# A change to a kernel

A Trainium2 kernel in raw Bass. Each change is traced through the code before it is run; then its result is given, and at the end why.

## The inputs

From the reference program:

~~~python
kernel_name = 'mk_seq_postln_d1_jaxref_r2_9bd3cb'
~~~

The reference program's inputs, by name, type and shape:

~~~text
L0_attn_x: float32 [4, 2048, 512]
L0_attn_band_importance: float32 [1, 1024]
L0_attn_Wq: float32 [512, 512]
L0_attn_bq: float32 [512]
L0_attn_Wk: float32 [512, 512]
L0_attn_bk: float32 [512]
L0_attn_Wv: float32 [512, 512]
L0_attn_bv: float32 [512]
L0_attn_Wo: float32 [512, 512]
L0_attn_bo: float32 [512]
L0_attn_gamma: float32 [512]
L0_attn_beta: float32 [512]
L0_ffn_weight: float32 [512, 512]
~~~

## The kernel

This version passes the check below. Parts that the changes do not touch are left out, as marked.

~~~python
from contextlib import ExitStack
import numpy as np
import concourse.bass as bass
from concourse import mybir
ALU = mybir.AluOpType
ACT = mybir.ActivationFunctionType
AX = mybir.AxisListType
F32 = mybir.dt.float32
F32R = mybir.dt.float32r
BF16 = mybir.dt.bfloat16
P = 128
NB, L, D = 4, 2048, 512
NH, HD = 16, 32
LBAND = 1024
TOPK = 3
HG = 4
NG = NH // HG
NS = NB * NG
IC = D // P
QB = 512
NQB = L // QB
NKC = L // P
UNITS = HG * (QB // P) * NQB
SCALE = 1.0 / float(np.sqrt(HD))
LN_EPS = 1e-5
MASKED = -2.0 ** 80
MAGIC = 1.5 * 2.0 ** 23
RMASK, RM0, RSTACK, RALL = 96, 97, 97, 99
PAD, FOUND = -5.0, -7.0
NSTK = 3 * 16
POOL_CHUNKS = [0, 1, 2, 4, 5, 7, 8, 10, 11]
NADD = len(POOL_CHUNKS) - 1
ADD_OF = {c: max(i - 1, 0) for i, c in enumerate(POOL_CHUNKS)}
PE_FIRST = next(c for c in range(NKC) if c not in POOL_CHUNKS)
FIRST_UNITS = 2
TPG = 4
NGRP = L // P // TPG
C_DVE = 65
def unit_steps():
    places = [(c, i) for c in range(FIRST_UNITS, NKC) for i in (0, 1, 1, 2, 2, 3) if i < 3 or c not in POOL_CHUNKS]
    steps = {}
    for u in range(UNITS):
        steps.setdefault(places[u * len(places) // UNITS], []).append(u)
    return steps
def wait_alone(eng, sem, value, passed):
    eng.wait_ge(sem, value)
    eng.sem_inc(passed, 1)
def build(nc, x, xT, wT, bqkv, woT, w_ffn, band, gamma, beta, bo, had, out):
    units_at = unit_steps()
    ctxT = nc.dram_tensor("ctxT_dram", (NS, P, L), F32, kind="Internal").ap()
    with ExitStack() as ctx:
        def sb(name, shape, dt=F32):
            return ctx.enter_context(nc.sbuf_tensor(name, shape, dt))
        def sem(name):
            return ctx.enter_context(nc.semaphore(name))
# ... lines 56 to 59 left out
        prob = sb("prob", [P, 3, HG, QB])
# ... lines 61 to 65 left out
        bias = sb("bias", [P, 3 * NG])
        hi = sb("hi", [P, 2, QB], F32R)
        lo = sb("lo", [P, 2, QB], F32R)
# ... lines 69 to 73 left out
        ident = sb("ident", [P, P])
        identb = sb("identb", [P, P], BF16)
        ones = sb("ones", [P, P])
        hadm = sb("hadm", [P, P])
        ternT = sb("ternT", [P, IC, D], BF16)
        wscale = sb("wscale", [P, D])
        small = sb("small", [P, 64])
        band_buf = vst[0:1].rearrange("p a c d -> p (a c d)")[:, 0:2 * (LBAND + 8)].rearrange("p (a n) -> p a n", a=2)
        stats = sb("stats", [P, TPG, 6])
        mv = sb("mv", [P, TPG, 2])
        lnv = sb("lnv", [P, TPG, 4])
        qsc = sb("qsc", [P, TPG, 4])
        rows = prob[:].rearrange("p a b c -> p (a b) c")
        tA = [rows[:, 3 * t, :] for t in range(4)]
        tB = [rows[:, 3 * t + 1, :] for t in range(4)]
        tC = [rows[:, 3 * t + 2, :] for t in range(4)]
        wo_sb = vst[:, 1].rearrange("p c d -> p (c d)").rearrange("p (g n) -> p g n", g=IC)
        gam, bet, bob = acc[:, 0, :], acc[:, 1, :], acc[:, 2, :]
        ps_s = ctx.enter_context(nc.psum_tensor("ps_s", [P, HG, QB], F32))
        ps_o = ctx.enter_context(nc.psum_tensor("ps_o", [P, QB], F32))
        ps_z = ctx.enter_context(nc.psum_tensor("ps_z", [P, QB], F32))
        ps_m = ctx.enter_context(nc.psum_tensor("ps_m", [P, 2, QB], F32))
        bank2 = [ps_o[:, :], ps_z[:, :], ps_m[:, 0, :], ps_m[:, 1, :]]
# ... lines 97 to 105 left out
        passed = sem("passed")
# ... lines 107 to 118 left out
        c_st = sem("c_st")
# ... lines 120 to 150 left out
        c_xb = sem("c_xb")
        c_xg = sem("c_xg")
        c_wo = sem("c_wo")
        c_ve = sem("c_ve")
        c_sd = sem("c_sd")
        c_n1 = sem("c_n1")
        c_ng = sem("c_ng")
        c_x1 = sem("c_x1")
        c_w = sem("c_w")
        c_ws = sem("c_ws")
        c_wt = sem("c_wt")
        c_wtc = sem("c_wtc")
        c_h = sem("c_h")
        c_q1 = sem("c_q1")
        c_q = sem("c_q")
        c_qt = sem("c_qt")
        c_qtc = sem("c_qtc")
        c_ffn = sem("c_ffn")
        c_o = sem("c_o")
        c_dve = sem("c_dve")
        k_stk = [sem("k_stk0"), sem("k_stk1")]
        xk_ld = [sem("xk_ld0"), sem("xk_ld1")]
        c_ld = [sem(f"c_ld{t}") for t in range(TPG)]
        block = ctx.enter_context(nc.Block())
        @block.sync
        def _(sp):
# ... lines 177 to 179 left out
            def load_w(dst, which, stage):
                g = stage & (NG - 1)
                return sp.dma_start(dst, wT[which].rearrange("(c p) n -> p c n", p=P)[:, :, bass.ds(g * P, P)])
# ... lines 183 to 213 left out
            def tokens(b):
                sp.wait_ge(pv, (b + 1) * (NG * NQB * NKC))
                sp.wait_ge(cst, (b + 1) * (NG * NQB * 16))
                sp.dma_start(wo_sb, woT.rearrange("(g p) n -> p g n", p=P)).then_inc(c_par, 16)
                sp.dma_start(gam, gamma.partition_broadcast(P)).then_inc(c_par, 16)
                sp.dma_start(bet, beta.partition_broadcast(P)).then_inc(c_par, 16)
                sp.dma_start(bob, bo.partition_broadcast(P)).then_inc(c_par, 16)
                with sp.Fori(0, NGRP) as gi:
                    grp = b * NGRP + gi
                    for t in range(TPG):
                        tok = gi * (TPG * P) + t * P
                        sp.dma_start(tC[t].rearrange("p (g n) -> p g n", g=NG),
                                     ctxT.rearrange("s p l -> p s l")[:, bass.ds(b * NG, NG), bass.ds(tok, P)])\
                            .then_inc(c_ld[t], 16)
                        sp.dma_start(tA[t], x[bass.ds(b * L + tok, P), :]).then_inc(c_ld[t], 16)
                    for t in range(TPG):
                        sp.wait_ge(c_o, grp * TPG + t + 1)
                        sp.dma_start(out[bass.ds(b * L + gi * (TPG * P) + t * P, P), :], tA[t]).then_inc(c_st, 16)
                    wait_alone(sp, c_st, (grp + 1) * (TPG * 16), passed)
            sp.dma_start(rows[0:1, 8:10, :], band.rearrange("a (b n) -> a b n", b=2)).then_inc(band_ld, 16)
            sp.dma_start(rows[:, 0:4, :], w_ffn.rearrange("(c p) n -> p c n", p=P)).then_inc(wf_ld, 16)
            load_w(wkv[:, 0], 1, 0).then_inc(wkv_ld, 16)
            load_w(wkv[:, 1], 2, 0).then_inc(wkv_ld, 16)
            load_w(wq[:], 0, 0).then_inc(wq_ld, 16)
            sp.dma_start(bias[:], bqkv).then_inc(bias_ld, 16)
            load_x(xk[:, 0], 0, 0).then_inc(xk_ld[0], 16)
            load_x(xk[:, 1], 0, 1).then_inc(xk_ld[1], 16)
# ... lines 241 to 273 left out
        def _(pe):
# ... lines 275 to 324 left out
            def attend(n, f, stage, par, j):
                pe.wait_ge(mcp, f)
                queries(f, stage + 1)
                pe.wait_ge(q_cur, (n + 1) * 48)
                scores(0, 0, par, j)
                scores(0, 1, par, j)
                for c in range(NKC):
                    for p in range(2):
                        pe.wait_ge(ex, n * (2 * NKC) + 2 * c + p + 1)
                        if c < NKC - 1:
                            scores(c + 1, p, par, j)
                        for u in units_at.get((c, p), ()):
                            unit(u, f, stage + 1, 1 - par)
                    if c == 0:
                        pe.wait_ge(q_lo, f + 1)
                    for h in range(HG):
                        mm = nc.tensor.matmul(ps_o[HD * h:HD * h + HD, :], vst[:, par, c, HD * h:HD * h + HD],
                                              prob[:, c % 3, h, :], start=c == 0, stop=c == NKC - 1)
                    if c in POOL_CHUNKS:
                        mm.then_inc(pv, 1)
                    for u in units_at.get((c, 2), ()):
                        unit(u, f, stage + 1, 1 - par)
                    if c not in POOL_CHUNKS:
                        column_sums(prob[:, c % 3], c == PE_FIRST, False).then_inc(pv, 1)
                    for u in units_at.get((c, 3), ()):
                        unit(u, f, stage + 1, 1 - par)
                pe.wait_ge(padd, (n + 1) * NADD)
                column_sums(acc, False, True).then_inc(zdone, 1)
                maxima_to_rows(f)
            def tokens(b):
                pe.wait_ge(c_par, (b + 1) * 64)
                pe.wait_ge(cnorm, (b + 1) * (NG * NQB))
                wait_alone(pe, mcp, (b + 1) * (NG * NQB) + NQB, passed)
                with pe.Fori(0, NGRP) as gi:
                    grp = b * NGRP + gi
                    for t in range(TPG):
                        pe.wait_ge(c_ld[t], (grp + 1) * 32)
                        for g in range(NG):
                            mm = nc.tensor.matmul(ps_s[:, t, :], tC[t][:, g * P:(g + 1) * P], wo_sb[:, g, :],
                                                  start=g == 0, stop=g == NG - 1)
                        mm.then_inc(c_wo, 1)
                    for t in range(TPG):
                        pe.wait_ge(c_w, grp * TPG + t + 1)
                        for c in range(IC):
                            mm = nc.tensor.transpose(bank2[t][:, c * P:(c + 1) * P], tC[t][:, c * P:(c + 1) * P], ident[:])
                        mm.then_inc(c_wt, 1)
                    for t in range(TPG):
                        pe.wait_ge(c_wtc, grp * TPG + t + 1)
                        for c in range(IC):
                            mm = nc.tensor.matmul(ps_s[:, t, c * P:(c + 1) * P], tA[t][:, c * P:(c + 1) * P], hadm[:],
                                                  start=True, stop=True)
                        mm.then_inc(c_h, 1)
                    for t in range(TPG):
                        pe.wait_ge(c_q, grp * TPG + t + 1)
                        for c in range(IC):
                            mm = nc.tensor.transpose(bank2[t].bitcast(BF16)[:, c * P:(c + 1) * P],
                                                     tA[t].bitcast(BF16)[:, c * P:(c + 1) * P], identb[:])
                        mm.then_inc(c_qt, 1)
                    for t in range(TPG):
                        pe.wait_ge(c_qtc, grp * TPG + t + 1)
                        for c in range(IC):
                            mm = nc.tensor.matmul(ps_s[:, t, :], tC[t].bitcast(BF16)[:, c * P:(c + 1) * P], ternT[:, c, :],
                                                  start=c == 0, stop=c == IC - 1)
                        mm.then_inc(c_ffn, 1)
# ... lines 389 to 406 left out
            with pe.Fori(0, NB) as b:
# ... lines 408 to 415 left out
                wait_alone(pe, c_st, (b + 1) * (NGRP * TPG * 16), passed)
        @block.scalar
        def _(act):
            def bias_of(which, stage):
                return bias[:, bass.ds((stage & (NG - 1)) + which * NG, 1)]
# ... lines 421 to 433 left out
            def maxima_rows(f):
                act.wait_ge(mtr, f + 1)
                nc.scalar.activation(mrow[:], ps_m[0:2 * HG * NQB, 0, 0:P], ACT.Copy).then_inc(mcp, 1)
            def attend(n, f, stage):
                queries(f, stage + 1)
                for c in range(NKC):
                    for p in range(2):
                        act.wait_ge(sc, n * (2 * NKC) + 2 * c + p + 1)
                        if c >= 3 and p == 0:
                            act.wait_ge(pv, n * NKC + c - 2)
                            if c - 3 in POOL_CHUNKS:
                                act.wait_ge(padd, n * NADD + ADD_OF[c - 3] + 1)
                        nc.scalar.activation(prob[:, c % 3, 2 * p:2 * p + 2, :], ps_s[:, 2 * p:2 * p + 2, :],
                                             ACT.Exp, scale=SCALE).then_inc(ex, 1)
                maxima_rows(f)
            def tokens(b):
                with act.Fori(0, NGRP) as gi:
                    grp = b * NGRP + gi
                    for k in range(2):
                        act.wait_ge(c_ve, grp * 3 + k + 1)
                        nc.scalar.activation(lnv[:, :, 1], lnv[:, :, 0], ACT.Sqrt).then_inc(c_sd, 1)
                    for t in range(TPG):
                        act.wait_ge(c_wt, grp * TPG + t + 1)
                        nc.scalar.activation(tA[t], bank2[t], ACT.Copy).then_inc(c_wtc, 1)
                    for t in range(TPG):
                        act.wait_ge(c_q1, grp * TPG + t + 1)
                        act.wait_ge(c_h, grp * TPG + t + 1)
                        nc.scalar.activation(tA[t].bitcast(BF16)[:, 0:D], tC[t], ACT.Copy, bias=-MAGIC).then_inc(c_q, 1)
                    for t in range(TPG):
                        act.wait_ge(c_qt, grp * TPG + t + 1)
                        act.wait_ge(c_q, grp * TPG + t + 1)
                        nc.scalar.activation(tC[t].bitcast(BF16)[:, 0:D], bank2[t].bitcast(BF16)[:, 0:D],
                                             ACT.Copy).then_inc(c_qtc, 1)
                    act.wait_ge(c_ve, grp * 3 + 3)
                    nc.scalar.activation(lnv[:, :, 1], lnv[:, :, 0], ACT.Sqrt).then_inc(c_sd, 1)
            act.wait_ge(band_mx, 1)
            nc.scalar.activation(band_e, band_row, ACT.Exp, bias=band_s[:, 0:1], accum_out=band_s[:, 1:2]).then_inc(band_ex, 1)
            act.wait_ge(bias_ld, 16)
            keys(0, 0)
            with act.Fori(0, NQB) as j:
                queries(j, 0)
                maxima_rows(j)
            with act.Fori(0, NB) as b:
# ... lines 477 to 484 left out
                wait_alone(act, c_st, (b + 1) * (NGRP * TPG * 16), passed)
        @block.vector
        def _(dve):
            def bias_of(which, stage):
                return bias[:, bass.ds((stage & (NG - 1)) + which * NG, 1)]
# ... lines 490 to 501 left out
            def maxima(f):
                for u in range(UNITS):
                    dve.wait_ge(msc, f * UNITS + u + 1)
                    m, kb = divmod(u, NQB)
                    nc.vector.tensor_reduce(umax[:, m, kb:kb + 1], ps_m[:, u % 2, :], AX.X, ALU.max).then_inc(mred, 1)
                dve.wait_ge(mred, (f + 1) * UNITS)
                nc.vector.tensor_reduce(negm[:], umax[:], AX.X, ALU.max, negate=True).then_inc(mstep, 1)
                dve.wait_ge(mstep, f * 2 + 1)
                nc.vector.tensor_copy(mhi[:], negm[:]).then_inc(mstep, 1)
                dve.wait_ge(mstep, f * 2 + 2)
                nc.vector.tensor_copy(msplit[:, 0:HG * NQB], mhi[:].bitcast(F32))
                nc.vector.tensor_tensor(msplit[:, HG * NQB:], negm[:], mhi[:].bitcast(F32), ALU.subtract).then_inc(mneg, 1)
            def normalise(n, stage):
                dve.wait_ge(zdone, n + 1)
                nc.vector.reciprocal(acc[:, 0, :], ps_z[:]).then_inc(zinv, 1)
                dve.wait_ge(zinv, n + 1)
                nc.vector.tensor_tensor(acc[:, 1, :], ps_o[:], acc[:, 0, :], ALU.mult).then_inc(cnorm, 1)
                dve.wait_ge(cnorm, n + 1)
                nc.vector.tensor_scalar(acc[:, 2, :], acc[:, 1, :], bias_of(2, stage), None, ALU.add).then_inc(cbias, 1)
            def tokens(b):
                wait_alone(dve, c_par, (b + 1) * 64, passed)
                with dve.Fori(0, NGRP) as gi:
                    grp = b * NGRP + gi
                    steps = [0]
                    def mark(ins):
                        steps[0] += 1
                        ins.then_inc(c_dve, 1)
                        return steps[0]
                    def own(k):
                        dve.wait_ge(c_dve, grp * C_DVE + k)
                    def statistics(t, src):
                        k = mark(nc.vector.bn_stats(stats[:, t, :], src))
                        wait_alone(dve, c_dve, grp * C_DVE + k, passed)
                        return mark(nc.vector.bn_aggr(mv[:, t, :], stats[:, t, :]))
                    def variances(last):
                        own(last)
                        nc.vector.tensor_scalar(lnv[:, :, 0], mv[:, :, 1], LN_EPS, None, ALU.add).then_inc(c_ve, 1)
                    def inverse_roots(k):
                        dve.wait_ge(c_sd, grp * 3 + k)
                        v, s, r, w = (lnv[:, :, i] for i in range(4))
                        own(mark(nc.vector.reciprocal(r, s)))
                        own(mark(nc.vector.tensor_tensor(w, r, r, ALU.mult)))
                        own(mark(nc.vector.tensor_tensor(w, w, v, ALU.mult)))
                        own(mark(nc.vector.tensor_scalar(w, w, -0.5, 1.5, ALU.mult, ALU.add)))
                        own(mark(nc.vector.tensor_tensor(r, r, w, ALU.mult)))
                    def normal(t, buf):
                        return nc.vector.tensor_scalar(buf, buf, mv[:, t, 0:1], lnv[:, t, 2:3], ALU.subtract, ALU.mult)
                    for t in range(TPG):
                        dve.wait_ge(c_wo, grp * TPG + t + 1)
                        dve.wait_ge(c_xb, grp * TPG + t + 1)
                        own(mark(nc.vector.tensor_tensor(tB[t], ps_s[:, t, :], tB[t], ALU.add)))
                        last = statistics(t, tB[t])
                    variances(last)
                    inverse_roots(1)
                    for t in range(TPG):
                        normal(t, tB[t]).then_inc(c_n1, 1)
                    for t in range(TPG):
                        dve.wait_ge(c_ng, grp * TPG + t + 1)
                        own(mark(nc.vector.tensor_tensor(tB[t], tB[t], tA[t], ALU.add)))
                        last = statistics(t, tB[t])
                    variances(last)
                    inverse_roots(2)
                    for t in range(TPG):
                        normal(t, tB[t]).then_inc(c_x1, 1)
                    for t in range(TPG):
                        dve.wait_ge(c_h, grp * TPG + t + 1)
                        last = mark(nc.vector.tensor_reduce(qsc[:, t, 0:1], ps_s[:, t, :], AX.X, ALU.max,
                                                            apply_absolute_value=True))
                    own(last)
                    own(mark(nc.vector.tensor_scalar(qsc[:, :, 1], qsc[:, :, 0], 1e-5, 1.0 / 7.0, ALU.max, ALU.mult)))
                    own(mark(nc.vector.reciprocal(qsc[:, :, 2], qsc[:, :, 1])))
                    for t in range(TPG):
                        own(mark(nc.vector.tensor_scalar(tC[t], ps_s[:, t, :], qsc[:, t, 2:3], 7.0, ALU.mult, ALU.min)))
                        nc.vector.tensor_scalar(tC[t], tC[t], -8.0, MAGIC, ALU.max, ALU.add).then_inc(c_q1, 1)
                    for t in range(TPG):
                        dve.wait_ge(c_ffn, grp * TPG + t + 1)
                        own(mark(nc.vector.scalar_tensor_tensor(out=tA[t], in0=ps_s[:, t, :], scalar=qsc[:, t, 1:2],
                                                                in1=wscale[:], op0=ALU.mult, op1=ALU.mult)))
                        own(mark(nc.vector.tensor_tensor(tA[t], tA[t], tB[t], ALU.add)))
                        last = statistics(t, tA[t])
                    variances(last)
                    inverse_roots(3)
                    for t in range(TPG):
                        normal(t, tA[t]).then_inc(c_o, 1)
                    assert steps[0] == C_DVE, steps[0]
            done = [0]
            def step(ins):
                done[0] += 1
                ins.then_inc(dstep, 1)
                dve.wait_ge(dstep, done[0])
            dve.wait_ge(band_ld, 16)
            nc.vector.tensor_reduce(band_s[:, 0:1], band_row, AX.X, ALU.max, negate=True).then_inc(band_mx, 1)
            step(nc.vector.memset(band_e_pad, PAD))
            dve.wait_ge(band_ex, 1)
# ... lines 596 to 625 left out
            with dve.Fori(0, NB) as b:
# ... lines 627 to 636 left out
                wait_alone(dve, c_st, (b + 1) * (NGRP * TPG * 16), passed)
        @block.gpsimd
        def _(pool):
            def attend(n, stage, j):
                for i in range(NADD):
                    c = POOL_CHUNKS[i + 1]
                    pool.wait_ge(ex, n * (2 * NKC) + 2 * c + 2)
                    if i == 0:
                        a = prob[:, POOL_CHUNKS[0] % 3]
                    else:
                        pool.wait_ge(padd, n * NADD + i)
                        a = acc[:]
                    nc.gpsimd.tensor_tensor(acc[:], a, prob[:, c % 3], ALU.add).then_inc(padd, 1)
                pool.wait_ge(cbias, n + 1)
                nc.gpsimd.dma_start(ctxT[bass.ds(stage, 1), :, bass.ds(j * QB, QB)].rearrange("s p l -> p (s l)"),
                                    acc[:, 2, :]).then_inc(cst, 16)
                wait_alone(pool, cst, (n + 1) * 16, passed)
            def tokens(b):
                wait_alone(pool, c_par, (b + 1) * 64, passed)
                with pool.Fori(0, NGRP) as gi:
                    grp = b * NGRP + gi
                    for t in range(TPG):
                        pool.wait_ge(c_ld[t], (grp + 1) * 32)
                        nc.gpsimd.tensor_tensor(tB[t], tA[t], bob, ALU.add).then_inc(c_xb, 1)
                    for t in range(TPG):
                        pool.wait_ge(c_xb, grp * TPG + t + 1)
                        nc.gpsimd.tensor_tensor(tA[t], tA[t], bet, ALU.add).then_inc(c_xg, 1)
                    for t in range(TPG):
                        pool.wait_ge(c_n1, grp * TPG + t + 1)
                        pool.wait_ge(c_xg, grp * TPG + t + 1)
                        nc.gpsimd.tensor_tensor(tB[t], tB[t], gam, ALU.mult).then_inc(c_ng, 1)
                    for t in range(TPG):
                        pool.wait_ge(c_x1, grp * TPG + t + 1)
                        a, s, o = tB[t], tA[t], tC[t]
                        half = D // 2
                        nc.gpsimd.tensor_tensor(s[:, 0:half], a[:, 0:half], a[:, half:], ALU.add).then_inc(c_ws, 1)
                        nc.gpsimd.tensor_tensor(s[:, half:], a[:, 0:half], a[:, half:], ALU.subtract).then_inc(c_ws, 1)
                        pool.wait_ge(c_ws, (grp * TPG + t + 1) * 3 - 1)
                        sv = s.rearrange("p (a b n) -> p a b n", a=2, b=2)
                        ov = o.rearrange("p (a b n) -> p a b n", a=2, b=2)
                        nc.gpsimd.tensor_tensor(ov[:, :, 0, :], sv[:, :, 0, :], sv[:, :, 1, :], ALU.add).then_inc(c_ws, 1)
                        nc.gpsimd.tensor_tensor(ov[:, :, 1, :], sv[:, :, 0, :], sv[:, :, 1, :], ALU.subtract)\
                            .then_inc(c_w, 1)
            nc.gpsimd.memset(ones[:], 1.0).then_inc(idf, 1)
            pool.wait_ge(idf, 1)
            nc.gpsimd.memset(ident[:], 0.0).then_inc(idf, 1)
            pool.wait_ge(idf, 2)
            nc.gpsimd.affine_select(out=ident[:], in_=ident[:], compare_op=ALU.not_equal, fill=1.0, base=0,
                                    pattern=[[-1, P]], channel_multiplier=1).then_inc(idf, 2)
            pool.wait_ge(idf, 4)
            nc.gpsimd.tensor_copy(identb[:], ident[:]).then_inc(idf, 1)
            pool.wait_ge(idf, 5)
# ... lines 689 to 697 left out
            with pool.Fori(0, NB) as b:
# ... lines 699 to 703 left out
                wait_alone(pool, c_st, (b + 1) * (NGRP * TPG * 16), passed)
def kernel(L0_attn_x, L0_attn_band_importance, L0_attn_Wq, L0_attn_bq, L0_attn_Wk, L0_attn_bk, L0_attn_Wv, L0_attn_bv,
# ... lines 706 to 713 left out
    def interleave(a):
        return a.reshape(-1, NG, HG, HD).transpose(0, 1, 3, 2).reshape(a.shape)
# ... lines 716 to 731 left out
    args = [nc.dram_tensor(k, v.shape, mybir.dt.from_np(v.dtype), kind="ExternalInput").ap() for k, v in arrays.items()]
    out = nc.dram_tensor("out_dram", (NB * L, D), F32, kind="ExternalOutput").ap()
# ... lines 734 to 737 left out
~~~

## The check

Each version is built for the chip and then run in the instruction-level simulator with its race detector on. The run must end, and the outputs must be finite and agree with the reference within bounds. A version can fail by a data race, a semaphore race, a deadlock, NaN or inf, wrong values, a read of memory that it has not written, or a refusal by the build. The simulator fills memory that was never written with NaN and refuses most reads of bytes that still belong to an earlier tile.

## Change 1, to the kernel above

~~~diff
--- before.py
+++ after.py
@@ -32,12 +32,14 @@
 NADD = len(POOL_CHUNKS) - 1
 ADD_OF = {c: max(i - 1, 0) for i, c in enumerate(POOL_CHUNKS)}
 PE_FIRST = next(c for c in range(NKC) if c not in POOL_CHUNKS)
-FIRST_UNITS = 2
-TPG = 4
-NGRP = L // P // TPG
-C_DVE = 65
+FIRST_UNITS = 3
+TPG = 2
+NPAIR = L // P // TPG
+CHAINS = 2 * NPAIR + 1
+D_FIRST, D_BOTH, D_LAST = 22, 36, 19
+D_BATCH = D_FIRST + (NPAIR - 1) * D_BOTH + D_LAST
 def unit_steps():
-    places = [(c, i) for c in range(FIRST_UNITS, NKC) for i in (0, 1, 1, 2, 2, 3) if i < 3 or c not in POOL_CHUNKS]
+    places = [(c, i) for c in range(FIRST_UNITS, NKC) for i in ((0, 1, 2, 2) if c in POOL_CHUNKS else (0, 1, 1, 2, 2, 3))]
     steps = {}
     for u in range(UNITS):
         steps.setdefault(places[u * len(places) // UNITS], []).append(u)
@@ -45,6 +47,13 @@
 def wait_alone(eng, sem, value, passed):
     eng.wait_ge(sem, value)
     eng.sem_inc(passed, 1)
+def pair_steps(eng, step):
+    step(0, 0, True, False)
+    step(1, 1, True, True)
+    with eng.Fori(0, (NPAIR - 2) // 2) as i:
+        for par in range(2):
+            step(i * 2 + (2 + par), par, True, True)
+    step(NPAIR, 0, False, True)
 def build(nc, x, xT, wT, bqkv, woT, w_ffn, band, gamma, beta, bo, had, out):
     units_at = unit_steps()
     ctxT = nc.dram_tensor("ctxT_dram", (NS, P, L), F32, kind="Internal").ap()
@@ -79,21 +88,26 @@
         wscale = sb("wscale", [P, D])
         small = sb("small", [P, 64])
         band_buf = vst[0:1].rearrange("p a c d -> p (a c d)")[:, 0:2 * (LBAND + 8)].rearrange("p (a n) -> p a n", a=2)
-        stats = sb("stats", [P, TPG, 6])
-        mv = sb("mv", [P, TPG, 2])
-        lnv = sb("lnv", [P, TPG, 4])
+        stats = sb("stats", [P, 2 * TPG, 6])
+        mv = sb("mv", [P, 2 * TPG, 2])
+        lnv = sb("lnv", [P, 2 * TPG, 4])
         qsc = sb("qsc", [P, TPG, 4])
         rows = prob[:].rearrange("p a b c -> p (a b) c")
-        tA = [rows[:, 3 * t, :] for t in range(4)]
-        tB = [rows[:, 3 * t + 1, :] for t in range(4)]
-        tC = [rows[:, 3 * t + 2, :] for t in range(4)]
+        tS = [rows[:, t, :] for t in range(2)]
+        tA = [rows[:, 2 + t, :] for t in range(2)]
+        tW = [[rows[:, 4 + 2 * i + t, :] for t in range(2)] for i in range(2)]
+        tR = [[rows[:, 8 + 2 * i + t, :] for t in range(2)] for i in range(2)]
+        tC = [hi[:, t, :].bitcast(F32) for t in range(2)]
+        tX = [lo[:, t, :].bitcast(F32) for t in range(2)]
         wo_sb = vst[:, 1].rearrange("p c d -> p (c d)").rearrange("p (g n) -> p g n", g=IC)
         gam, bet, bob = acc[:, 0, :], acc[:, 1, :], acc[:, 2, :]
         ps_s = ctx.enter_context(nc.psum_tensor("ps_s", [P, HG, QB], F32))
         ps_o = ctx.enter_context(nc.psum_tensor("ps_o", [P, QB], F32))
         ps_z = ctx.enter_context(nc.psum_tensor("ps_z", [P, QB], F32))
         ps_m = ctx.enter_context(nc.psum_tensor("ps_m", [P, 2, QB], F32))
-        bank2 = [ps_o[:, :], ps_z[:, :], ps_m[:, 0, :], ps_m[:, 1, :]]
+        ps_wo = [ps_s[:, t, :] for t in range(2)]
+        ps_h = [ps_s[:, 2 + t, :] for t in range(2)]
+        ps_t = [ps_o[:, :], ps_z[:, :]]
         wf = rows[:, 0:4, :]
         ternb = rows[:, 4:6, :].rearrange("p a n -> p (a n)").bitcast(BF16).rearrange("p (c n) -> p c n", c=IC)
         neg, diag = rows[:, 6, :], rows[:, 7, :]
@@ -170,7 +184,8 @@
         c_dve = sem("c_dve")
         k_stk = [sem("k_stk0"), sem("k_stk1")]
         xk_ld = [sem("xk_ld0"), sem("xk_ld1")]
-        c_ld = [sem(f"c_ld{t}") for t in range(TPG)]
+        c_ldc = [sem(f"c_ldc{t}") for t in range(TPG)]
+        c_ldx = [sem(f"c_ldx{t}") for t in range(TPG)]
         block = ctx.enter_context(nc.Block())
         @block.sync
         def _(sp):
@@ -218,18 +233,36 @@
                 sp.dma_start(gam, gamma.partition_broadcast(P)).then_inc(c_par, 16)
                 sp.dma_start(bet, beta.partition_broadcast(P)).then_inc(c_par, 16)
                 sp.dma_start(bob, bo.partition_broadcast(P)).then_inc(c_par, 16)
-                with sp.Fori(0, NGRP) as gi:
-                    grp = b * NGRP + gi
+                for t in range(2):
+                    sp.wait_ge(k_stk[t], (b * NG + NG + 1) * (2 * NSTK))
+                def load_context(k, t):
+                    sp.dma_start(tC[t].rearrange("p (g n) -> p g n", g=NG),
+                                 ctxT.rearrange("s p l -> p s l")[:, bass.ds(b * NG, NG), bass.ds(k * (TPG * P) + t * P, P)])\
+                        .then_inc(c_ldc[t], 16)
+                def load_rows(k, t):
+                    sp.dma_start(tX[t], x[bass.ds(b * L + k * (TPG * P) + t * P, P), :]).then_inc(c_ldx[t], 16)
+                def load_next(k):
+                    g = b * NPAIR + k
                     for t in range(TPG):
-                        tok = gi * (TPG * P) + t * P
-                        sp.dma_start(tC[t].rearrange("p (g n) -> p g n", g=NG),
-                                     ctxT.rearrange("s p l -> p s l")[:, bass.ds(b * NG, NG), bass.ds(tok, P)])\
-                            .then_inc(c_ld[t], 16)
-                        sp.dma_start(tA[t], x[bass.ds(b * L + tok, P), :]).then_inc(c_ld[t], 16)
+                        sp.wait_ge(c_wo, g * TPG + t + 1)
+                        load_context(k + 1, t)
                     for t in range(TPG):
-                        sp.wait_ge(c_o, grp * TPG + t + 1)
-                        sp.dma_start(out[bass.ds(b * L + gi * (TPG * P) + t * P, P), :], tA[t]).then_inc(c_st, 16)
-                    wait_alone(sp, c_st, (grp + 1) * (TPG * 16), passed)
+                        sp.wait_ge(c_xg, g * TPG + t + 1)
+                        load_rows(k + 1, t)
+                def store(k):
+                    for t in range(TPG):
+                        sp.wait_ge(c_o, (b * NPAIR + k) * TPG + t + 1)
+                        sp.dma_start(out[bass.ds(b * L + k * (TPG * P) + t * P, P), :], tA[t]).then_inc(c_st, 16)
+                for t in range(TPG):
+                    load_context(0, t)
+                    load_rows(0, t)
+                load_next(0)
+                with sp.Fori(0, NPAIR - 2) as i:
+                    load_next(i + 1)
+                    store(i)
+                store(NPAIR - 2)
+                store(NPAIR - 1)
+                wait_alone(sp, c_st, (b + 1) * (NPAIR * TPG * 16), passed)
             sp.dma_start(rows[0:1, 8:10, :], band.rearrange("a (b n) -> a b n", b=2)).then_inc(band_ld, 16)
             sp.dma_start(rows[:, 0:4, :], w_ffn.rearrange("(c p) n -> p c n", p=P)).then_inc(wf_ld, 16)
             load_w(wkv[:, 0], 1, 0).then_inc(wkv_ld, 16)
@@ -355,37 +388,47 @@
                 pe.wait_ge(c_par, (b + 1) * 64)
                 pe.wait_ge(cnorm, (b + 1) * (NG * NQB))
                 wait_alone(pe, mcp, (b + 1) * (NG * NQB) + NQB, passed)
-                with pe.Fori(0, NGRP) as gi:
-                    grp = b * NGRP + gi
-                    for t in range(TPG):
-                        pe.wait_ge(c_ld[t], (grp + 1) * 32)
-                        for g in range(NG):
-                            mm = nc.tensor.matmul(ps_s[:, t, :], tC[t][:, g * P:(g + 1) * P], wo_sb[:, g, :],
-                                                  start=g == 0, stop=g == NG - 1)
+                def step(k, par, head, tail):
+                    g = b * NPAIR + k
+                    w = tW[1 - par]
+                    def output_projection(t):
+                        pe.wait_ge(c_ldc[t], (g + 1) * 16)
+                        if tail:
+                            pe.wait_ge(c_n1, g * TPG)
+                        for h in range(NG):
+                            mm = nc.tensor.matmul(ps_wo[t], tC[t][:, h * P:(h + 1) * P], wo_sb[:, h, :],
+                                                  start=h == 0, stop=h == NG - 1)
                         mm.then_inc(c_wo, 1)
-                    for t in range(TPG):
-                        pe.wait_ge(c_w, grp * TPG + t + 1)
-                        for c in range(IC):
-                            mm = nc.tensor.transpose(bank2[t][:, c * P:(c + 1) * P], tC[t][:, c * P:(c + 1) * P], ident[:])
-                        mm.then_inc(c_wt, 1)
-                    for t in range(TPG):
-                        pe.wait_ge(c_wtc, grp * TPG + t + 1)
-                        for c in range(IC):
-                            mm = nc.tensor.matmul(ps_s[:, t, c * P:(c + 1) * P], tA[t][:, c * P:(c + 1) * P], hadm[:],
-                                                  start=True, stop=True)
-                        mm.then_inc(c_h, 1)
-                    for t in range(TPG):
-                        pe.wait_ge(c_q, grp * TPG + t + 1)
-                        for c in range(IC):
-                            mm = nc.tensor.transpose(bank2[t].bitcast(BF16)[:, c * P:(c + 1) * P],
-                                                     tA[t].bitcast(BF16)[:, c * P:(c + 1) * P], identb[:])
-                        mm.then_inc(c_qt, 1)
-                    for t in range(TPG):
-                        pe.wait_ge(c_qtc, grp * TPG + t + 1)
-                        for c in range(IC):
-                            mm = nc.tensor.matmul(ps_s[:, t, :], tC[t].bitcast(BF16)[:, c * P:(c + 1) * P], ternT[:, c, :],
-                                                  start=c == 0, stop=c == IC - 1)
-                        mm.then_inc(c_ffn, 1)
+                    if head:
+                        output_projection(0)
+                    if tail:
+                        for t in range(TPG):
+                            pe.wait_ge(c_w, (g - 1) * TPG + t + 1)
+                            for c in range(IC):
+                                mm = nc.tensor.transpose(ps_t[t][:, c * P:(c + 1) * P], w[t][:, c * P:(c + 1) * P], ident[:])
+                            mm.then_inc(c_wt, 1)
+                        for t in range(TPG):
+                            pe.wait_ge(c_wtc, (g - 1) * TPG + t + 1)
+                            for c in range(IC):
+                                mm = nc.tensor.matmul(ps_h[t][:, c * P:(c + 1) * P], tA[t][:, c * P:(c + 1) * P], hadm[:],
+                                                      start=True, stop=True)
+                            mm.then_inc(c_h, 1)
+                    if head:
+                        output_projection(1)
+                    if tail:
+                        for t in range(TPG):
+                            pe.wait_ge(c_q, (g - 1) * TPG + t + 1)
+                            for c in range(IC):
+                                mm = nc.tensor.transpose(ps_t[t].bitcast(BF16)[:, c * P:(c + 1) * P],
+                                                         tA[t].bitcast(BF16)[:, c * P:(c + 1) * P], identb[:])
+                            mm.then_inc(c_qt, 1)
+                        for t in range(TPG):
+                            pe.wait_ge(c_qtc, (g - 1) * TPG + t + 1)
+                            for c in range(IC):
+                                mm = nc.tensor.matmul(ps_h[t], w[t].bitcast(BF16)[:, c * P:(c + 1) * P], ternT[:, c, :],
+                                                      start=c == 0, stop=c == IC - 1)
+                            mm.then_inc(c_ffn, 1)
+                pair_steps(pe, step)
             pe.wait_ge(idf, 5)
             pe.wait_ge(tern_ok, 1)
             for c in range(IC):
@@ -413,7 +456,7 @@
                             n = stage * NQB + j
                             attend(n, n + NQB, stage, par, j)
                 tokens(b)
-                wait_alone(pe, c_st, (b + 1) * (NGRP * TPG * 16), passed)
+                wait_alone(pe, c_st, (b + 1) * (NPAIR * TPG * 16), passed)
         @block.scalar
         def _(act):
             def bias_of(which, stage):
@@ -447,25 +490,34 @@
                                              ACT.Exp, scale=SCALE).then_inc(ex, 1)
                 maxima_rows(f)
             def tokens(b):
-                with act.Fori(0, NGRP) as gi:
-                    grp = b * NGRP + gi
-                    for k in range(2):
-                        act.wait_ge(c_ve, grp * 3 + k + 1)
-                        nc.scalar.activation(lnv[:, :, 1], lnv[:, :, 0], ACT.Sqrt).then_inc(c_sd, 1)
-                    for t in range(TPG):
-                        act.wait_ge(c_wt, grp * TPG + t + 1)
-                        nc.scalar.activation(tA[t], bank2[t], ACT.Copy).then_inc(c_wtc, 1)
-                    for t in range(TPG):
-                        act.wait_ge(c_q1, grp * TPG + t + 1)
-                        act.wait_ge(c_h, grp * TPG + t + 1)
-                        nc.scalar.activation(tA[t].bitcast(BF16)[:, 0:D], tC[t], ACT.Copy, bias=-MAGIC).then_inc(c_q, 1)
-                    for t in range(TPG):
-                        act.wait_ge(c_qt, grp * TPG + t + 1)
-                        act.wait_ge(c_q, grp * TPG + t + 1)
-                        nc.scalar.activation(tC[t].bitcast(BF16)[:, 0:D], bank2[t].bitcast(BF16)[:, 0:D],
-                                             ACT.Copy).then_inc(c_qtc, 1)
-                    act.wait_ge(c_ve, grp * 3 + 3)
-                    nc.scalar.activation(lnv[:, :, 1], lnv[:, :, 0], ACT.Sqrt).then_inc(c_sd, 1)
+                def step(k, par, head, tail):
+                    g = b * NPAIR + k
+                    w = tW[1 - par]
+                    former = (g - 1) * TPG
+                    chain = b * CHAINS + k * 2
+                    def roots(number, cols):
+                        act.wait_ge(c_ve, number)
+                        nc.scalar.activation(lnv[:, cols, 1], lnv[:, cols, 0], ACT.Sqrt).then_inc(c_sd, 1)
+                    if tail:
+                        for t in range(TPG):
+                            if not isinstance(k, int) or k > 1:
+                                act.wait_ge(c_st, former * 16)
+                            act.wait_ge(c_wt, former + t + 1)
+                            nc.scalar.activation(tA[t], ps_t[t], ACT.Copy).then_inc(c_wtc, 1)
+                        for t in range(TPG):
+                            act.wait_ge(c_q1, former + t + 1)
+                            act.wait_ge(c_h, former + t + 1)
+                            nc.scalar.activation(tA[t].bitcast(BF16)[:, 0:D], w[t], ACT.Copy, bias=-MAGIC).then_inc(c_q, 1)
+                    if head:
+                        roots(chain + 1, slice(0, TPG))
+                    if tail:
+                        for t in range(TPG):
+                            act.wait_ge(c_qt, former + t + 1)
+                            act.wait_ge(c_q, former + t + 1)
+                            nc.scalar.activation(w[t].bitcast(BF16)[:, 0:D], ps_t[t].bitcast(BF16)[:, 0:D],
+                                                 ACT.Copy).then_inc(c_qtc, 1)
+                    roots(chain + 1 + head, slice(0 if head else TPG, 2 * TPG if tail else TPG))
+                pair_steps(act, step)
             act.wait_ge(band_mx, 1)
             nc.scalar.activation(band_e, band_row, ACT.Exp, bias=band_s[:, 0:1], accum_out=band_s[:, 1:2]).then_inc(band_ex, 1)
             act.wait_ge(bias_ld, 16)
@@ -482,7 +534,7 @@
                             n = stage * NQB + j
                             attend(n, n + NQB, stage)
                 tokens(b)
-                wait_alone(act, c_st, (b + 1) * (NGRP * TPG * 16), passed)
+                wait_alone(act, c_st, (b + 1) * (NPAIR * TPG * 16), passed)
         @block.vector
         def _(dve):
             def bias_of(which, stage):
@@ -520,70 +572,79 @@
                 nc.vector.tensor_scalar(acc[:, 2, :], acc[:, 1, :], bias_of(2, stage), None, ALU.add).then_inc(cbias, 1)
             def tokens(b):
                 wait_alone(dve, c_par, (b + 1) * 64, passed)
-                with dve.Fori(0, NGRP) as gi:
-                    grp = b * NGRP + gi
+                def step(k, par, head, tail):
+                    g = b * NPAIR + k
+                    former = (g - 1) * TPG
+                    r, r0, w0 = tR[par], tR[1 - par], tW[1 - par]
+                    chain = b * CHAINS + k * 2
+                    base = b * D_BATCH + (D_FIRST - D_BOTH + k * D_BOTH if tail else 0)
                     steps = [0]
                     def mark(ins):
                         steps[0] += 1
                         ins.then_inc(c_dve, 1)
                         return steps[0]
                     def own(k):
-                        dve.wait_ge(c_dve, grp * C_DVE + k)
-                    def statistics(t, src):
-                        k = mark(nc.vector.bn_stats(stats[:, t, :], src))
-                        wait_alone(dve, c_dve, grp * C_DVE + k, passed)
-                        return mark(nc.vector.bn_aggr(mv[:, t, :], stats[:, t, :]))
-                    def variances(last):
+                        dve.wait_ge(c_dve, base + k)
+                    def statistics(col, src):
+                        k = mark(nc.vector.bn_stats(stats[:, col, :], src))
+                        wait_alone(dve, c_dve, base + k, passed)
+                        return mark(nc.vector.bn_aggr(mv[:, col, :], stats[:, col, :]))
+                    def inverse_roots(last, number, cols):
                         own(last)
-                        nc.vector.tensor_scalar(lnv[:, :, 0], mv[:, :, 1], LN_EPS, None, ALU.add).then_inc(c_ve, 1)
-                    def inverse_roots(k):
-                        dve.wait_ge(c_sd, grp * 3 + k)
-                        v, s, r, w = (lnv[:, :, i] for i in range(4))
+                        nc.vector.tensor_scalar(lnv[:, cols, 0], mv[:, cols, 1], LN_EPS, None, ALU.add).then_inc(c_ve, 1)
+                        dve.wait_ge(c_sd, number)
+                        v, s, r, w = (lnv[:, cols, i] for i in range(4))
                         own(mark(nc.vector.reciprocal(r, s)))
                         own(mark(nc.vector.tensor_tensor(w, r, r, ALU.mult)))
                         own(mark(nc.vector.tensor_tensor(w, w, v, ALU.mult)))
                         own(mark(nc.vector.tensor_scalar(w, w, -0.5, 1.5, ALU.mult, ALU.add)))
                         own(mark(nc.vector.tensor_tensor(r, r, w, ALU.mult)))
-                    def normal(t, buf):
-                        return nc.vector.tensor_scalar(buf, buf, mv[:, t, 0:1], lnv[:, t, 2:3], ALU.subtract, ALU.mult)
-                    for t in range(TPG):
-                        dve.wait_ge(c_wo, grp * TPG + t + 1)
-                        dve.wait_ge(c_xb, grp * TPG + t + 1)
-                        own(mark(nc.vector.tensor_tensor(tB[t], ps_s[:, t, :], tB[t], ALU.add)))
-                        last = statistics(t, tB[t])
-                    variances(last)
-                    inverse_roots(1)
-                    for t in range(TPG):
-                        normal(t, tB[t]).then_inc(c_n1, 1)
-                    for t in range(TPG):
-                        dve.wait_ge(c_ng, grp * TPG + t + 1)
-                        own(mark(nc.vector.tensor_tensor(tB[t], tB[t], tA[t], ALU.add)))
-                        last = statistics(t, tB[t])
-                    variances(last)
-                    inverse_roots(2)
-                    for t in range(TPG):
-                        normal(t, tB[t]).then_inc(c_x1, 1)
-                    for t in range(TPG):
-                        dve.wait_ge(c_h, grp * TPG + t + 1)
-                        last = mark(nc.vector.tensor_reduce(qsc[:, t, 0:1], ps_s[:, t, :], AX.X, ALU.max,
-                                                            apply_absolute_value=True))
-                    own(last)
-                    own(mark(nc.vector.tensor_scalar(qsc[:, :, 1], qsc[:, :, 0], 1e-5, 1.0 / 7.0, ALU.max, ALU.mult)))
-                    own(mark(nc.vector.reciprocal(qsc[:, :, 2], qsc[:, :, 1])))
-                    for t in range(TPG):
-                        own(mark(nc.vector.tensor_scalar(tC[t], ps_s[:, t, :], qsc[:, t, 2:3], 7.0, ALU.mult, ALU.min)))
-                        nc.vector.tensor_scalar(tC[t], tC[t], -8.0, MAGIC, ALU.max, ALU.add).then_inc(c_q1, 1)
-                    for t in range(TPG):
-                        dve.wait_ge(c_ffn, grp * TPG + t + 1)
-                        own(mark(nc.vector.scalar_tensor_tensor(out=tA[t], in0=ps_s[:, t, :], scalar=qsc[:, t, 1:2],
-                                                                in1=wscale[:], op0=ALU.mult, op1=ALU.mult)))
-                        own(mark(nc.vector.tensor_tensor(tA[t], tA[t], tB[t], ALU.add)))
-                        last = statistics(t, tA[t])
-                    variances(last)
-                    inverse_roots(3)
-                    for t in range(TPG):
-                        normal(t, tA[t]).then_inc(c_o, 1)
-                    assert steps[0] == C_DVE, steps[0]
+                    def normal(col, buf):
+                        return nc.vector.tensor_scalar(buf, buf, mv[:, col, 0:1], lnv[:, col, 2:3], ALU.subtract, ALU.mult)
+                    def attention_sum(t):
+                        dve.wait_ge(c_wo, g * TPG + t + 1)
+                        dve.wait_ge(c_xb, g * TPG + t + 1)
+                        own(mark(nc.vector.tensor_tensor(r[t], ps_wo[t], r[t], ALU.add)))
+                        return statistics(t, r[t])
+                    if head:
+                        attention_sum(0)
+                    if tail:
+                        for t in range(TPG):
+                            dve.wait_ge(c_h, former + t + 1)
+                            last = mark(nc.vector.tensor_reduce(qsc[:, t, 0:1], ps_h[t], AX.X, ALU.max,
+                                                                apply_absolute_value=True))
+                        own(last)
+                        own(mark(nc.vector.tensor_scalar(qsc[:, :, 1], qsc[:, :, 0], 1e-5, 1.0 / 7.0, ALU.max, ALU.mult)))
+                        own(mark(nc.vector.reciprocal(qsc[:, :, 2], qsc[:, :, 1])))
+                        for t in range(TPG):
+                            own(mark(nc.vector.tensor_scalar(w0[t], ps_h[t], qsc[:, t, 2:3], 7.0, ALU.mult, ALU.min)))
+                            nc.vector.tensor_scalar(w0[t], w0[t], -8.0, MAGIC, ALU.max, ALU.add).then_inc(c_q1, 1)
+                    if head:
+                        last = attention_sum(1)
+                        inverse_roots(last, chain + 1, slice(0, TPG))
+                        for t in range(TPG):
+                            normal(t, r[t]).then_inc(c_n1, 1)
+                    if tail:
+                        for t in range(TPG):
+                            dve.wait_ge(c_ffn, former + t + 1)
+                            own(mark(nc.vector.scalar_tensor_tensor(out=tA[t], in0=ps_h[t], scalar=qsc[:, t, 1:2],
+                                                                    in1=wscale[:], op0=ALU.mult, op1=ALU.mult)))
+                            own(mark(nc.vector.tensor_tensor(tA[t], tA[t], r0[t], ALU.add)))
+                            last = statistics(TPG + t, tA[t])
+                    if head:
+                        for t in range(TPG):
+                            dve.wait_ge(c_ng, g * TPG + t + 1)
+                            own(mark(nc.vector.tensor_tensor(r[t], r[t], tS[t], ALU.add)))
+                            last = statistics(t, r[t])
+                    inverse_roots(last, chain + 1 + head, slice(0 if head else TPG, 2 * TPG if tail else TPG))
+                    if head:
+                        for t in range(TPG):
+                            normal(t, r[t]).then_inc(c_x1, 1)
+                    if tail:
+                        for t in range(TPG):
+                            normal(TPG + t, tA[t]).then_inc(c_o, 1)
+                    assert steps[0] == (D_BOTH if head and tail else D_FIRST if head else D_LAST), steps[0]
+                pair_steps(dve, step)
             done = [0]
             def step(ins):
                 done[0] += 1
@@ -634,7 +695,7 @@
                             maxima(n + NQB)
                             normalise(n, stage)
                 tokens(b)
-                wait_alone(dve, c_st, (b + 1) * (NGRP * TPG * 16), passed)
+                wait_alone(dve, c_st, (b + 1) * (NPAIR * TPG * 16), passed)
         @block.gpsimd
         def _(pool):
             def attend(n, stage, j):
@@ -653,30 +714,45 @@
                 wait_alone(pool, cst, (n + 1) * 16, passed)
             def tokens(b):
                 wait_alone(pool, c_par, (b + 1) * 64, passed)
-                with pool.Fori(0, NGRP) as gi:
-                    grp = b * NGRP + gi
+                def add_bias(k, t, par):
+                    pool.wait_ge(c_ldx[t], (b * NPAIR + k + 1) * 16)
+                    nc.gpsimd.tensor_tensor(tR[par][t], tX[t], bob, ALU.add).then_inc(c_xb, 1)
+                def add_beta(k, t):
+                    pool.wait_ge(c_xb, (b * NPAIR + k) * TPG + t + 1)
+                    nc.gpsimd.tensor_tensor(tS[t], tX[t], bet, ALU.add).then_inc(c_xg, 1)
+                def step(k, par, more=True):
+                    g = b * NPAIR + k
                     for t in range(TPG):
-                        pool.wait_ge(c_ld[t], (grp + 1) * 32)
-                        nc.gpsimd.tensor_tensor(tB[t], tA[t], bob, ALU.add).then_inc(c_xb, 1)
+                        pool.wait_ge(c_n1, g * TPG + t + 1)
+                        pool.wait_ge(c_xg, g * TPG + t + 1)
+                        nc.gpsimd.tensor_tensor(tR[par][t], tR[par][t], gam, ALU.mult).then_inc(c_ng, 1)
                     for t in range(TPG):
-                        pool.wait_ge(c_xb, grp * TPG + t + 1)
-                        nc.gpsimd.tensor_tensor(tA[t], tA[t], bet, ALU.add).then_inc(c_xg, 1)
-                    for t in range(TPG):
-                        pool.wait_ge(c_n1, grp * TPG + t + 1)
-                        pool.wait_ge(c_xg, grp * TPG + t + 1)
-                        nc.gpsimd.tensor_tensor(tB[t], tB[t], gam, ALU.mult).then_inc(c_ng, 1)
-                    for t in range(TPG):
-                        pool.wait_ge(c_x1, grp * TPG + t + 1)
-                        a, s, o = tB[t], tA[t], tC[t]
+                        pool.wait_ge(c_x1, g * TPG + t + 1)
+                        a, s, o = tR[par][t], tS[t], tW[par][t]
                         half = D // 2
                         nc.gpsimd.tensor_tensor(s[:, 0:half], a[:, 0:half], a[:, half:], ALU.add).then_inc(c_ws, 1)
                         nc.gpsimd.tensor_tensor(s[:, half:], a[:, 0:half], a[:, half:], ALU.subtract).then_inc(c_ws, 1)
-                        pool.wait_ge(c_ws, (grp * TPG + t + 1) * 3 - 1)
+                        pool.wait_ge(c_ws, (g * TPG + t + 1) * 3 - 1)
                         sv = s.rearrange("p (a b n) -> p a b n", a=2, b=2)
                         ov = o.rearrange("p (a b n) -> p a b n", a=2, b=2)
                         nc.gpsimd.tensor_tensor(ov[:, :, 0, :], sv[:, :, 0, :], sv[:, :, 1, :], ALU.add).then_inc(c_ws, 1)
                         nc.gpsimd.tensor_tensor(ov[:, :, 1, :], sv[:, :, 0, :], sv[:, :, 1, :], ALU.subtract)\
                             .then_inc(c_w, 1)
+                        if more:
+                            add_bias(k + 1, t, 1 - par)
+                    if more:
+                        for t in range(TPG):
+                            pool.wait_ge(c_w, g * TPG + t + 1)
+                            add_beta(k + 1, t)
+                for t in range(TPG):
+                    add_bias(0, t, 0)
+                for t in range(TPG):
+                    add_beta(0, t)
+                step(0, 0)
+                with pool.Fori(0, (NPAIR - 2) // 2) as i:
+                    step(i * 2 + 1, 1)
+                    step(i * 2 + 2, 0)
+                step(NPAIR - 1, 1, more=False)
             nc.gpsimd.memset(ones[:], 1.0).then_inc(idf, 1)
             pool.wait_ge(idf, 1)
             nc.gpsimd.memset(ident[:], 0.0).then_inc(idf, 1)
@@ -701,7 +777,7 @@
                     with pool.Fori(0, NQB) as j:
                         attend(stage * NQB + j, stage, j)
                 tokens(b)
-                wait_alone(pool, c_st, (b + 1) * (NGRP * TPG * 16), passed)
+                wait_alone(pool, c_st, (b + 1) * (NPAIR * TPG * 16), passed)
 def kernel(L0_attn_x, L0_attn_band_importance, L0_attn_Wq, L0_attn_bq, L0_attn_Wk, L0_attn_bk, L0_attn_Wv, L0_attn_bv,
            L0_attn_Wo, L0_attn_bo, L0_attn_gamma, L0_attn_beta, L0_ffn_weight):
     import concourse.bacc as bacc
~~~

### Trace

1. The diff, in order.
- Constants: `FIRST_UNITS` 3, `TPG` 2, `NPAIR` = 2048/128/2 = 8, `CHAINS` = 17, `D_BATCH` = 22 + 7*36 + 19 = 293; new unit places.
- `pair_steps`: steps 0, 1, a loop, then step 8.
- Buffers: `stats`, `mv`, `lnv` get 4 columns. `tS` is rows 0-1, `tA` 2-3, `tW` 4-7, `tR` 8-11; `tC` is `hi`, `tX` is `lo`.
- PSUM: `ps_wo` is `ps_s` banks 0-1, `ps_h` banks 2-3, `ps_t` is `ps_o` and `ps_z`.
- Semaphores `c_ldc`, `c_ldx` replace `c_ld`.
- SP, PE, ACT, DVE and Pool: token phase pipelined over pairs; batch-end waits on `c_st` become (b+1)*256.

2. Unit places. Chunks 3 to 15 hold seven chunks outside the pool list (42 places) and six inside (24), so 66 places for 64 units. Index `u*66//64` ends at 64. The keys follow PE order (0, 1, 2, 3), and key 3 occurs only where column sums are made. All units are issued, in ascending order, as `maxima` expects. `unit` is left out.

3. Step numbers. The loop runs 3 trips: k = 2..7 with par = k mod 2, then k = 8 with par 0. Pool runs 0, then (1,2), (3,4), (5,6), then 7 with par 1. In step 8 `tW[1-par]` is `tW[1]`, which Pool wrote for pair 7. The names agree.

4. DVE counts. Head only: 3+3 attention marks, 5 roots, 3+3, 5 roots = 22. The tail adds 2 reductions, 2 scale steps, 2 clamps and 2*4 = 8, making 36. Tail only: 6+8+5 = 19. Base at k=1 is 22-36+36 = 22; at k=8 it is 274; the batch ends at 293. The assertion and every `own` value hold.

5. Root chains. Step 0 gives `c_ve` 1 and 2, step k gives 2k+1 and 2k+2, step 8 gives 17. ACT waits for the same numbers, and its column slices equal those of DVE. At step 1 the second chain reads `mv[:, 2:4]`, written by the tail statistics just before; `own(last)` uses the later head mark, so it covers them. No unwritten column is read.

6. Are `hi` and `lo` free when the loads land? SP adds `sp.wait_ge(k_stk[t], (b * NG + NG + 1) * (2 * NSTK))`. Four blocks per stage on two parities give 2*48 per stage and semaphore; at b=0 that is 5 stages, the initial one plus four. This fits `mcp` at (b+1)*16+4, which also counts one stage ahead. The bodies of `stack`, `keys` and `low_part` are left out, so the printed wait is what can be checked. SP's final wait on `c_st` precedes the next batch.

7. Load semaphores. `load_context(k+1, t)` follows `c_wo` of pair k, whose matmul waited for `c_ldc[t]` at (g+1)*16. So one transfer at a time uses each semaphore, as the Trainium skill's DMA page asks (one semaphore per in-flight slot). `load_rows(k+1, t)` follows `c_xg`; `add_beta` reads `tX` after waiting on `c_xb`, so both readers of the old rows are finished.

8. Is `c_st` sound with two stores in flight? ACT waits for (g-1)*2*16 before writing `tA` for pair g-1. That is the full total of stores through pair g-2. The stores of g-1 need `c_o`, which needs this very write, so no later increment can fill the count. At k=1 the wait is absent, but the required b*256 was met at the batch end. A loop k is not an `int` and takes the wait. `tA` is protected.

9. PSUM. `ps_wo[t]` is rewritten after `c_n1` reaches g*2, so both sums of the previous pair are read. At k=0 PE has itself waited for every `ex`. `ps_h[t]`: the Hadamard product waits on `c_wtc`, behind ACT's wait for stores through pair k-2, hence behind `c_o` and the DVE read. The ternary product waits on `c_qtc`, behind `c_q` and `c_q1`, so the clamp reads are complete. `ps_t[t]`: the fp32 transpose of pair k-1 comes after PE waited for `c_qtc` of k-2; the bf16 one waits on `c_q`, later than `c_wtc` on ACT. The skill's PSUM page forbids two engines in one bank and quadrant; each handover here has a semaphore.

10. `tR`. Pool in step k writes `tR[1-par][t]` for pair k+1 while DVE step k reads `r0 = tR[1-par]` for pair k-1. Can these meet? `add_bias` follows `pool.wait_ge(c_x1, ...)`, and DVE issues the x1 normals after both `r0` additions, each closed by `own`. They cannot.

11. `tW` and `tS`. Pool step k+1 overwrites the `tW` of pair k-1 after `c_x1` of k+1; DVE waited for `c_ffn` of k-1 back in step k, so the PE reads are done. DVE writes `w0` after `c_h`, which lies behind the PE transposes. `tS` becomes scratch after `c_x1`, behind the DVE add; `add_beta` of the next pair follows `c_w` for both tiles. `c_ws` reaches 3*idx+2 once both halves of tile idx are done, as the wait says.

12. First writes to `prob` rows in a batch: Pool waits for `c_par`, whose transfers SP issued after `pv` and `cst`. Rows 8-9 have no reader left. DVE reads `tR` only after `c_xb`, and the next batch starts after `c_st`.

13. Deadlock, middle trip k=3. PE projects tile 0 (`c_ldc` of 3 came from `load_next(2)`), transposes pair 2 and makes `c_wt`. ACT needs stores through pair 1: SP issues `store(1)` after `load_next(2)`, which needs `c_wo` and `c_xg` of pair 2, both already made. DVE takes tile 0, gets `c_h`, gives `c_q1`; PE projects tile 1; DVE gives `c_ve`; ACT has finished `c_q` and does the root, then `c_qtc` and the second root. Pool has meanwhile finished `c_w` of 2. `load_next(3)` needs `c_wo` and `c_xg` of 3, neither of which needs `store(2)`. At the end SP loads pair 7 at i=5 and stores 6 and 7. No cycle.

14. Legality: Pool operands are all SBUF, PE outputs stay within one bank, and `hi[:, t, :]` has 512 elements like the rows. Growth is a few dozen bytes; the semaphore count is unchanged.

15. Nothing found breaks the order. The riskiest new access is the context load into `hi` beside the hidden key staging, closed by the `k_stk` wait; next is ACT's rewrite of `tA`, closed by the `c_st` wait. The forecast is a pass, with some doubt left by the hidden helpers.

Verdict before the run: it passes the check (chance of passing: 84 in 100).

### Result

The version passed the check.

## Why change 1 passed

A near version failed with a data race:

~~~text
RaceCondition: Single-core race (core 0)
WRITE(prob) without proper synchronization with prior op READ(prob) that updates c_st to 208, but this WRITE only waited on c_st >= 192. The prior op is SDMA packets on HWDGE queue of SP (qSPDynamicHW) engines 0,1,2,3,4,5,6,7,8,9,10,11,12,13,14,15 (#301 on engine 0).
Prior Instruction I-659 :  SP DMACopy out=[dt.float32@out_dram_set:R[SP_tmp_657][[512, 128], [1, 512]], R64[SP_bcreg1_lo:SP_bcreg1_hi]] in=[dt.float32@prob_set+1024:[[6144, 128], [1, 512]], R64[SP_bcreg1_lo:SP_bcreg1_hi]] queue=qSPDynamicHW mode=Copy oob_is_err=True cce_op=AluOpType.bypass single_packet=False ant_dge_precooked=True  update:S[c_st]+=16
[cut]
~~~

From that version to this one:

~~~diff
--- before.py
+++ after.py
@@ -501,5 +501,5 @@
                     if tail:
                         for t in range(TPG):
-                            if not isinstance(k, int):
+                            if not isinstance(k, int) or k > 1:
                                 act.wait_ge(c_st, former * 16)
                             act.wait_ge(c_wt, former + t + 1)
~~~

The weakest place is the last step, `step(NPAIR, 0, False, True)`. There ACT copies pair 7 into `tA` while SP may still be storing pair 6 from the same rows. SP issues `store(NPAIR - 2)` with no wait for landing, so only ACT's `act.wait_ge(c_st, former * 16)` protects the rows.

`pair_steps` passes a Python `int` for steps 0, 1 and 8. The near version tested only `not isinstance(k, int)`, so step 8 got no wait. The last one executed was in step 7, with `former` = 6*2 = 12 and a threshold of 192 in batch 0. The message matches. It names the SP store that brings `c_st` to 208, the 13th, which is pair 6, tile 0. Its source offset 1024 is row 2, `tA[0]`. The writing instruction is cut off; it is likely ACT's copy `nc.scalar.activation(tA[t], ps_t[t], ACT.Copy)`.

With `or k > 1`, step 8 waits for 14*16 = 224, all stores through pair 6. Those of pair 7 need `c_o`, which depends on this copy, so they cannot fill the count. Step 1 needs no wait: its total, b*256, was met at the previous batch's end.

The deciding rule comes from code and message: a compute write over a store's source must come after that store is known complete, here by ACT's wait for the full count on `c_st`. The DMA page agrees that only the full increment signals completion. The passing result says nothing of a chip; not run.

The trace in hindsight. The forecast was right. Step 8 decided it: the wait covers every store of the earlier pairs, and only `k=1` goes without it. It explains loop values of `k` but never shows that step 8, an `int`, takes the wait through `k > 1`, the very case the near version missed.

Step 14 is false at "Growth is a few dozen bytes": `stats`, `mv` and `lnv` had 4 columns before and have 4 now, while `qsc` falls from 4 to 2, so the printed buffers shrink by 32 bytes per partition.

Steps 2 and 6 rested partly on left-out helpers (`unit`, `stack`, `keys`, `low_part`). The pass settles for the simulator that the `k_stk` wait and the unit placement hold.

To carry over. When a pipelined loop is peeled and a wait is guarded by the type or value of the step index, evaluate the guard for every peeled call, the last included. Compare the threshold it leaves with the full count of the DMA that still reads the buffer.
